# A change to a kernel

A Trainium2 kernel in raw Bass. Each change is traced through the code before it is run; then its result is given, and at the end why.

## The inputs

From the reference program:

~~~python
kernel_name = 'mk_gnn_ffn_d1_gnn_r32_28a0b5'
~~~

The reference program's inputs, by name, type and shape:

~~~text
x: float32 [50000, 256]
src: int32 [50000]
dst: int32 [50000]
L0_gnn_W1_l: float32 [256, 256]
L0_gnn_b1: float32 [256]
L0_gnn_W1_r: float32 [256, 256]
L0_gnn_W2_l: float32 [256, 256]
L0_gnn_b2: float32 [256]
L0_gnn_W2_r: float32 [256, 256]
L0_ffn_attention_mask: float32 [8, 1, 1, 128]
L0_ffn_wr: float32 [256, 1]
L0_ffn_br: float32 [1]
L0_ffn_w1: float32 [256, 1024]
L0_ffn_b1: float32 [1024]
L0_ffn_w2: float32 [1024, 256]
L0_ffn_b2: float32 [256]
~~~

## The kernel

This version passes the check below. Parts that the changes do not touch are left out, as marked.

~~~python
import concourse.bass as bass
from concourse import mybir
from contextlib import ExitStack
def gnn_ffn_kernel(nc, x, src, dst, W1_l, b1, W1_r, W2_l, b2, W2_r, wr, br, F1, fb1, F2, fb2, out):
    fp32, f32r = mybir.dt.float32, mybir.dt.float32r
    i32, u32 = mybir.dt.int32, mybir.dt.uint32
    ALU, ACT, AX = mybir.AluOpType, mybir.ActivationFunctionType, mybir.AxisListType
    ds = bass.ds
    N, D = x.shape
    E = dst.shape[0]
    H = F1.shape[1]
    P = 128
    KD, KH = D // P, H // P
    R, TN = 125, 4
    GN = R * TN
    NG = N // GN
    NE, TE, EC = 100, 5, P
    NT = N // NE
# ... lines 19 to 22 left out
    OCT = 8
    MAIN_OCTS = -(-KSEL // (R * OCT))
    MAIN = MAIN_OCTS * OCT
    REST_OCTS = -(-(KSEL // NC + 1) * (NC - MAIN) // (R * OCT))
    OVER_OCTS = 5
# ... lines 28 to 37 left out
    rest_dram = nc.dram_tensor("rest_rows", [(REST_OCTS + 1) * OCT * R, 2], i32).ap()
    stat_dram = nc.dram_tensor("row_stats", [N, 4], fp32).ap()
    ctx = ExitStack()
    with ctx:
        def sb(name, shape, dt=fp32):
            return ctx.enter_context(nc.sbuf_tensor("sb_" + name, shape, dt))
        def sems(prefix, names):
            return {n: ctx.enter_context(nc.semaphore(prefix + n)) for n in names.split()}
        ident, ones = sb("ident", [P, P]), sb("ones", [P, P])
        ones_r = sb("ones_r", [P, P], f32r)
        iota_n, tile_base = sb("iota_n", [P, GN]), sb("tile_base", [P, NT])
        tri = sb("tri", [R, R])
        col_rank = sb("col_rank", [R, NC])
        lane = sb("lane", [R, 2])
        eps_col = sb("eps_col", [P, 1])
# ... lines 53 to 81 stand in the diff
        XTH, XTL, ATH, ATL = (U[:, n * part:(n + 1) * part].rearrange("p (s k n) -> p s k n", s=2, k=KD)
                              for n in range(4))
        HTH, HTL = (U[:, n * KH * GN:(n + 1) * KH * GN].rearrange("p (h n) -> p h n", h=KH) for n in range(2))
        CTH, CTL = sb("CTH", [P, KD, GN], f32r), sb("CTL", [P, KD, GN], f32r)
        GL = sb("GL", [P, 2, GN])
# ... lines 87 to 104 left out
        near_i, near = sb("near_i", [R, 2], i32), sb("near", [R, 2])
        thr, blk_f, blk_cnt, lo_f = (sb(n, [R, TN]) for n in ("thr", "blk_f", "blk_cnt", "lo_f"))
        blk_u, lo_i = sb("blk_u", [R, TN], u32), sb("lo_i", [R, TN], i32)
# ... lines 108 to 113 left out
        place, place_col = sb("place", [1, NG]), sb("place_col", [NG, 1])
# ... lines 115 to 120 left out
        wx, wxn, wg, wgb = wides(X, 5), wides(XN, 5), wides(G, 6), wides(GB, 6)
        place_at = GB[0:NG].rearrange("p s k d -> p (s k d)")[:, 0:NG]
# ... lines 123 to 131 stand in the diff
        c = sems("c_", "step counted total cand octs over8 over rest_in stat_done stat_out max8 tab8 idx sidx g0 g1 sc0 sc1 "
                       "x2 T hiT loT h1 gelu hhi hlo m2a m2b y")
        ctx.enter_context(nc.allow_non_contiguous_dma(reason="a few columns of the set-up"))
        block = ctx.enter_context(nc.Block())
        def rows_of(t, g):
            return t.rearrange("(g k p) d -> g p k d", k=TN, p=R)[ds(g, 1)].rearrange("g p k d -> (g p) k d")
        SPREAD = 16 * (R // 16)
        def load_rows(eng, tile, rows, done):
            eng.dma_start(tile[0:SPREAD], rows[0:SPREAD]).then_inc(done, 16)
            eng.dma_start(tile[SPREAD:R], rows[SPREAD:R]).then_inc(done, 16)
        def store_rows(eng, rows, tile, done):
            eng.dma_start(rows[0:SPREAD], tile[0:SPREAD]).then_inc(done, 16)
            eng.dma_start(rows[SPREAD:R], tile[SPREAD:R]).then_inc(done, 16)
        def operand(e, n):
            own = (n < KD) == (e is b)
            return own, n % KD, n % KD + (0 if own else KD)
        dst_blk, src_blk = (t.rearrange("(p j) -> p j", p=R) for t in (dst, src))
# ... lines 149 to 161 stand in the diff
            sp.wait_ge(q["ends"], 1)
            sp.dma_start(ends_dram.rearrange("c p -> p c"), run_end[:, :]).then_inc(q["dram_out"], 16)
            sp.wait_ge(q["dram_out"], 16)
            sp.dma_start(run_row[:, :, :], ends_dram[None, :, :]).then_inc(q["ends_in"], 16)
            sp.wait_ge(q["carries"], 1)
# ... lines 167 to 189 stand in the diff
                for j, start in enumerate(starts):
                    sp.dma_start(edge_tab[:, ds(TE * g + j, 1), :].rearrange("p a w -> p (a w)"),
                                 rec[ds(start, EC), :]).then_inc(a[f"rec{s4}"], 16)
            def store_h(g, s):
                sp.wait_ge(a["h"], g + 1)
# ... lines 195 to 215 stand in the diff
            def repair(f, second):
                sp.wait_ge(q["fix_ok"], 1)
                num = sp.value_load(fix_num[0:1, 0:1], min_val=0, max_val=NG)
                with sp.If(num > 0):
                    with sp.Fori(0, num) as k:
# ... lines 221 to 224 left out
                        sp.dma_start(X[0:R, 0], rows_of(x, g)).then_inc(f["rows"], 16)
                        sp.dma_start(XN[0:R, 0], rows_of(h_dram if second else x, g)).then_inc(f["rows"], 16)
# ... lines 227 to 230 left out
                        sp.dma_start(rows_of(out if second else h_dram, g), O[:, 0]).then_inc(f["st"], 16)
# ... lines 232 to 274 left out
            sp.sem_inc(q["waited"], 1)
            with sp.Fori(MAIN_OCTS, octs + 1) as m:
                for w, tab in enumerate((n_tab, q_tab)):
                    rows = rest_dram.rearrange("(m c p) w -> m p c w", c=OCT, p=R)[ds(m - MAIN_OCTS, 1), :, :, w]
                    sp.dma_start(tab[:, ds(OCT * m, OCT)], rows.rearrange("m p c -> (m p) c").bitcast(u32)).then_inc(c["rest_in"], 16)
                sp.wait_ge(c["rest_in"], 32 * (m - (MAIN_OCTS - 1)))
                sp.sem_inc(q["waited"], 1)
        @block.gpsimd
        def _(pool):
            gp = nc.gpsimd
            def wait_apart(done, count):
                pool.wait_ge(done, count)
                gp.tensor_tensor(pool_scrap[:, :], ones[0:1, 0:1], ones[0:1, 0:1], ALU.mult)
# ... lines 288 to 295 stand in the diff
                             pattern=[[1, R]], channel_multiplier=-1)
            gp.memset(ones[:, :], 1.0)
            iota(thr[:, :], [[NE, TN]], 0, NE * TN)
            iota(iota_n[:, :], [[1, GN]], 0, 0)
            iota(tile_base[:, :], [[NE, NT]], 0, 0)
# ... lines 301 to 307 stand in the diff
            gp.dma_start(wr_row[:, :], wr.rearrange("d a -> a d").broadcast_to([R, D])).then_inc(q["bias_ld"], 16)
            gp.dma_start(br_col[:, :], br.rearrange("(a d) -> a d", a=1).broadcast_to([R, 1])).then_inc(q["bias_ld"], 16)
            pool.wait_ge(q["blk_idx"], 1)
            for k in range(TN):
                gp.indirect_dma_start(out=wg[k].bitcast(i32), out_offset=None, in_=dst_blk,
                                      in_offset=bass.IndirectOffsetOnAxis(ap=blk_u[:, k:k + 1], axis=0),
                                      bounds_check=R - 1, oob_is_err=False).then_inc(q["row_in"], 16)
            def fetch(out_t, table, offsets, done):
                for j in range(offsets.shape[1]):
                    gp.indirect_dma_start(out=out_t[:, j], out_offset=None, in_=table,
                                          in_offset=bass.IndirectOffsetOnAxis(ap=offsets[:, j:j + 1], axis=0),
                                          bounds_check=N - 1, oob_is_err=False).then_inc(done, 16)
            def edge_sources(g, s, done):
                gp.tensor_copy(idx[:, s, :], edge_tab[:, ds(TE * g, TE), 0].bitcast(i32)).then_inc(done, 1)
                wait_apart(done, g + 1)
# ... lines 323 to 334 stand in the diff
            def repair(f, second):
                pool.wait_ge(q["fix_ok"], 1)
                num = pool.value_load(fix_num[0:1, 0:1], min_val=0, max_val=NG)
                with pool.If(num > 0):
                    with pool.Fori(0, num) as k:
# ... lines 340 to 342 left out
                        with pool.Fori(0, chunks) as j:
                            pool.wait_ge(f["rec"], 16 * (before + j) + 16)
                            pool.sem_inc(q["waited"], 1)
                            gp.tensor_copy(idx[:, 0, 0:1], fix_rec[:, 0:1].bitcast(i32)).then_inc(f["idx"], 1)
                            pool.wait_ge(f["idx"], before + j + 1)
                            pool.sem_inc(q["waited"], 1)
                            fetch((GB if second else G)[:, 0], h_dram if second else x, idx[:, 0, 0:1], q["fix_ga"])
                            pool.wait_ge(q["fix_ga"], 16)
                            gp.inc_swdge_sem([q["fix_ga"]], [16], mode="sub")
# ... lines 352 to 372 left out
                gp.tensor_copy(iq[:, s, :], q_tab[:, ds(TN * n, TN)]).then_inc(c["idx"], 1)
# ... lines 374 to 411 left out
                        pool.sem_inc(q["waited"], 1)
# ... lines 413 to 430 left out
        def _(dve):
            v = nc.vector
            taken = {}
            def after(ins, on):
                taken[on.name] = taken.get(on.name, 0) + 1
                ins.then_inc(on, 1)
                dve.wait_ge(on, taken[on.name])
            def weight_low(n):
                _, _, at, hi, lo = weights[n]
                dve.wait_ge(q["w_hi"], n + 1)
                after(v.tensor_tensor(lo[:, :, :].rearrange(flat), at, hi[:, :, :].rearrange(flat).bitcast(fp32),
                                      ALU.subtract), q["w_lo"])
            st = q["dve_step"]
# ... lines 444 to 446 left out
            v.memset(eps_col[:, :], EPS)
            v.memset(pad_rec[:, :], 0.0)
# ... lines 449 to 456 stand in the diff
            v.tensor_copy(dst_f, dst_i)
            dve.wait_ge(q["near_in"], 48)
            v.tensor_copy(blk_last[:, :], blk_last_i[:, :]).then_inc(q["blk_last_ok"], 1)
            after(v.tensor_copy(near[:, :], near_i[:, :]), st)
# ... lines 461 to 466 left out
            v.tensor_reduce(run_end[:, 1:2], before, AX.X, ALU.min)
            v.tensor_reduce(run_end[:, 3:4], behind, AX.X, ALU.min)
            v.tensor_tensor(wgb[0][:, 1:EB], dst_f[:, 0:EB - 1], dst_f[:, 1:EB], ALU.is_le)
            after(v.tensor_tensor(wgb[0][:, 0:1], near[:, 0:1], dst_f[:, 0:1], ALU.is_le), st)
# ... lines 471 to 477 stand in the diff
                                accum_out=blk_f[:, k:k + 1])
            after(v.memset(carry_row[:, :, :], 0.0), st)
            after(v.tensor_copy(blk_u[:, :], blk_f[:, :]), q["blk_idx"])
            weight_low(0)
            dve.wait_ge(q["ends_in"], 16)
            v.tensor_tensor_scan(scan_row[:, 0, :], run_row[:, 1, :], run_row[:, 0, :], 0.0, ALU.mult, ALU.add)
            after(v.tensor_tensor_scan(scan_row[:, 1, ::-1], run_row[:, 3, ::-1], run_row[:, 2, ::-1], 0.0,
                                       ALU.mult, ALU.add), st)
            v.tensor_copy(carry_row[:, 0, 1:R], scan_row[:, 0, 0:R - 1])
# ... lines 487 to 498 stand in the diff
            v.tensor_tensor_scan(from_start, before, one, carry_in[:, 0:1], ALU.mult, ALU.add)
            after(v.tensor_tensor_scan(to_end[:, ::-1], behind[:, ::-1], one, carry_in[:, 1:2], ALU.mult, ALU.add), st)
            after(v.scalar_tensor_tensor(deg, from_start, -1.0, to_end, ALU.add, ALU.add), st)
            v.reciprocal(stat[:, :, 2], deg)
# ... lines 503 to 516 stand in the diff
            v.memset(bound[:, NT:NT + 1], float(E))
            v.tensor_copy(bound[:, 0:NT], lo_row[:, :])
            after(v.tensor_reduce(ordered[:, :], run_row[:, 4, :], AX.X, ALU.min), st)
            v.tensor_tensor(tile_cnt[:, :], bound[:, 1:NT + 1], bound[:, 0:NT], ALU.subtract)
            v.tensor_tensor(number, bound[:, TE:NT + 1:TE], bound[:, 0:NT:TE], ALU.subtract)
# ... lines 522 to 536 left out
            after(v.tensor_tensor(place[:, :], key, flag, ALU.mult), q["place"])
# ... lines 538 to 540 left out
            after(v.tensor_scalar(place_at, iota_n[0:NG, 1:NG + 1], place_col[:, 0:1], None, ALU.is_equal), q["place"])
            v.tensor_copy(fix_before[:, :], number)
            v.tensor_copy(fix_num[:, :], fix_sum[:, :])
            dve.wait_ge(q["listed"], 2)
            after(v.tensor_scalar(fix_list[:, :], banks[2][0:1, 0:NG], float(-N), 0.0, ALU.add, ALU.max), st)
            dve.sem_inc(q["fix_ok"], 1)
# ... lines 547 to 549 left out
            def low_parts(g, s, e, blocks):
                for n in blocks:
                    own, d, bank = operand(e, n)
                    hi, lo = (XTH, XTL) if own else (ATH, ATL)
                    dve.wait_ge(e["hi"], 2 * KD * g + n + 1)
                    v.tensor_tensor(lo[:, s, d, :], banks[bank][:, 0:GN], hi[:, s, d, :].bitcast(fp32),
                                    ALU.subtract).then_inc(e["lo"], 1)
            def edge_ends(g, s, e, first):
                if not first:
                    dve.wait_ge(e["A"], KD * (g - 1))
# ... lines 560 to 572 stand in the diff
                for k in range(TN + TE):
                    rows = R if k < TN else P
                    last = v.bn_aggr(MV[0:rows, s, k, :], ST[0:rows, s, k, :])
                last.then_inc(a["aggr"], 1)
            def rstd_a(g, s):
                dve.wait_ge(a["sqrt"], g + 1)
                v.reciprocal(RR[:, s, :], RT[:, s, :]).then_inc(a["rstd"], 1)
                dve.wait_ge(a["rstd"], g + 1)
                v.scalar_tensor_tensor(NMR[:, s, :], MV[:, s, :, 0], -1.0, RR[:, s, :], ALU.mult, ALU.mult).then_inc(a["nmr"], 1)
# ... lines 582 to 607 stand in the diff
                    n[0] += 1
                    assert n[0] <= per
                    ins.then_inc(on, 1)
                    dve.wait_ge(on, base + n[0])
# ... lines 612 to 618 stand in the diff
                    with dve.Fori(0, num) as k:
                        g = dve.value_load(fix_list[0:1, ds(k, 1)], min_val=0, max_val=NG - 1)
                        chunks = dve.value_load(fix_chunks[0:1, ds(g, 1)], min_val=1, max_val=CH_MAX)
                        before = dve.value_load(fix_before[0:1, ds(g, 1)], min_val=0, max_val=NG * CH_MAX)
                        step_, rows_n = counted(f["row_step"], ROW_STEPS * k, ROW_STEPS)
                        step_(v.memset(fix_sums[:, :, :], 0.0))
                        with dve.Fori(0, chunks) as j:
                            chunk, n = counted(f["step"], CHUNK_STEPS * (before + j), CHUNK_STEPS)
                            dve.wait_ge(f["in"], before + j + 1)
                            dve.sem_inc(q["waited"], 1)
                            if not second:
                                chunk(v.bn_stats(ST[:, 0, 0, :], G[:, 0, 0, :]))
                                v.bn_aggr(MV[:, 0, 0, :], ST[:, 0, 0, :]).then_inc(f["aggr"], 1)
                                dve.wait_ge(f["sqrt"], before + j + 1)
# ... lines 633 to 649 left out
                        dve.wait_ge(f["rows"], 32 * k + 32)
                        dve.sem_inc(q["waited"], 1)
                        def stats(aggr_done, sqrt_done, count):
# ... lines 653 to 659 left out
                            step_(v.reciprocal(RR[0:R, 0, 0:TN], RT[0:R, 0, 0:TN]))
                        if not second:
                            stats(f["row_aggr"], f["row_sqrt"], k + 1)
# ... lines 663 to 669 stand in the diff
                        for d in range(KD):
                            last = v.tensor_copy(XTH[:, 0, d, :], banks[d][:, 0:GN])
                        step_(last)
                        for d in range(KD):
                            last = v.tensor_tensor(XTL[:, 0, d, :], banks[d][:, 0:GN], XTH[:, 0, d, :].bitcast(fp32), ALU.subtract)
                        last.then_inc(f["lo"], 1)
                        dve.wait_ge(f["D"], k + 1)
                        for m in range(TN // 2):
                            rows = (X[0:R, 0] if second else O[:, 0])[:, 2 * m:2 * m + 2, :].rearrange("p k d -> p (k d)")
# ... lines 679 to 695 left out
            def x1_b(g, s, turn):
                dve.wait_ge(b["D"], g + 1)
                dve.wait_ge(b[f"x{s}"], 32 * (turn + 1))
                for m in range(TN // 2):
                    rows = X[0:R, s, 2 * m:2 * m + 2, :].rearrange("p k d -> p (k d)")
# ... lines 701 to 768 left out
            hi, lo, above, equal, flip, bits = wxn[0], wxn[1], wxn[2], wxn[3], wxn[4].bitcast(i32), wgb[0].bitcast(i32)
# ... lines 770 to 839 left out
            def next_over(step, m):
                at, done = slice(OCT * m, OCT * m + OCT), 3 * (OVER_OCTS * step + m)
# ... lines 842 to 851 left out
                dve.sem_inc(q["waited"], 1)
# ... lines 853 to 918 left out
                    dve.sem_inc(q["waited"], 1)
# ... lines 920 to 929 left out
        def _(act):
            s_ = nc.scalar
            def high_parts(g, s, e, first, blocks):
                for n in blocks:
                    own, d, bank = operand(e, n)
                    act.wait_ge(e["T" if own else "A"], KD * g + d + 1)
                    if not first and n == 0:
                        act.wait_ge(e["D"], g - 1)
                    s_.activation((XTH if own else ATH)[:, s, d, :], banks[bank][:, 0:GN], ACT.Copy).then_inc(e["hi"], 1)
# ... lines 939 to 957 stand in the diff
                act.wait_ge(a["D"], g + 1)
                if not first:
                    act.wait_ge(a[f"st{s}"], 32 * turn)
                for m in range(TN // 2):
                    last = s_.activation(O[:, s, 2 * m:2 * m + 2, :].rearrange("p k d -> p (k d)"),
                                         banks[4 + 2 * s + m][0:R, :], ACT.Relu)
                last.then_inc(a["h"], 1)
            def load_weight(n):
                w, k, at, _, _ = weights[n]
                if n >= len(convs):
                    act.wait_ge(q["w_lo"], n)
                act.dma_start(at.rearrange("p (k n) -> p k n", k=k), w.rearrange("(k p) n -> p k n", p=P)).then_inc(q["w_ld"], 16)
            for n in range(len(convs)):
                load_weight(n)
            for n, (_, _, at, hi, _) in enumerate(weights):
                if n >= len(convs):
                    load_weight(n)
# ... lines 975 to 1003 stand in the diff
                num = act.value_load(fix_num[0:1, 0:1], min_val=0, max_val=NG)
                with act.If(num > 0):
                    with act.Fori(0, num) as k:
                        if not second:
# ... lines 1008 to 1010 left out
                            with act.Fori(0, chunks) as j:
                                act.wait_ge(f["aggr"], before + j + 1)
                                s_.activation(RT[:, 0, 0:1], MV[:, 0, 0, 1:2], ACT.Sqrt, bias=eps_col[:, 0:1]).then_inc(f["sqrt"], 1)
                        act.wait_ge(f["row_aggr"], k + 1)
                        s_.activation(RT[0:R, 0, 0:TN], MV[0:R, 0, 0:TN, 1], ACT.Sqrt,
                                      bias=eps_col[0:R, 0:1]).then_inc(f["row_sqrt"], 1)
                act.wait_ge(f["done"], 1)
            def base_b(g, s, turn, first):
                act.wait_ge(b["aggr"], g + 1)
# ... lines 1020 to 1023 left out
                for k in range(TN):
                    last = s_.activation(O[:, s, k, :], X[0:R, s, k, :], ACT.Identity, bias=NMR[0:R, s, k:k + 1],
                                         scale=RP[0:R, s, k:k + 1])
# ... lines 1027 to 1052 left out
            def high_c(n, first):
                for d in range(KD):
# ... lines 1055 to 1057 left out
                    s_.activation(CTH[:, d, :], banks[d][:, 0:GN], ACT.Copy).then_inc(c["hiT"], 1)
            def turn_c(n, first):
                for h in range(KH):
# ... lines 1061 to 1063 left out
                    s_.activation(GL[:, h % 2, :], banks[2 + h % 4][:, 0:GN], ACT.Gelu_apprx_tanh,
                                  bias=fb1_col[:, h:h + 1]).then_inc(c["gelu"], 1)
# ... lines 1066 to 1069 left out
            with act.Fori(1, octs) as i:
                turn_c(2 * i, False)
                turn_c(2 * i + 1, False)
        @block.tensor
# ... lines 1074 to 1081 stand in the diff
            t.matmul(banks[2][0:1, 0:NG], lane[0:NG, 0:1], place_at, start=True, stop=True).then_inc(q["listed"], 1)
            pe.wait_ge(q["w_lo"], len(convs))
            def three(o, lh, ll, rh, rl, last, first=False):
                t.matmul(o, lh, rh, start=first, stop=False)
                t.matmul(o, lh, rl, start=False, stop=False)
                return t.matmul(o, ll, rh, start=False, stop=last)
            def transposes(rows, done):
                for d in range(KD):
                    for k in range(TN):
                        last = t.transpose(banks[d][:, R * k:R * k + R], rows[0:R, k, P * d:P * d + P], ident[0:R, 0:R])
                    last.then_inc(done, 1)
            def neighbours(edges, s, done):
                for d in range(KD):
                    for j in range(TE):
                        last = t.matmul(banks[KD + d][:, NE * j:NE * j + NE], edges[:, j, P * d:P * d + P], S[:, s, j, :],
                                        start=True, stop=True)
                    last.then_inc(done, 1)
# ... lines 1099 to 1136 stand in the diff
                    pe.wait_ge(b["lo"], 2 * KD * g - KD)
                transposes(XN[:, s], b["T"])
                pe.wait_ge(b[f"ga{s}"], 16 * TE * (turn + 1))
                pe.wait_ge(b["Sw"], g + 1)
                if not first:
                    pe.wait_ge(b["lo"], 2 * KD * g)
                neighbours(GB[:, s], s, b["A"])
            def outputs_b(g, s, first):
# ... lines 1145 to 1151 stand in the diff
                with pe.If(num > 0):
                    with pe.Fori(0, num) as k:
# ... lines 1154 to 1156 left out
                        with pe.Fori(0, chunks) as j:
                            pe.wait_ge(f["op"], before + j + 1)
                            for d in range(KD + 1):
                                rows = GB[:, 0, 0, P * d:P * d + P] if d < KD else ones[:, :]
                                last = t.matmul(banks[KD + d][:, 0:GN], rows, S[:, 0].rearrange("p k n -> p (k n)"),
                                                start=True, stop=True)
                            last.then_inc(f["sums"], 1)
# ... lines 1164 to 1170 stand in the diff
            inputs_b(0, 0, 0, True)
            for g in range(2):
# ... lines 1173 to 1204 left out
            def turn_c(n, s, first):
                pe.wait_ge(c["loT"], KD * (n + 1))
                for h in range(KH):
# ... lines 1208 to 1210 left out
                    for d in range(KD):
                        at = slice(P * h, P * h + P)
# ... lines 1213 to 1216 left out
                for k in range(TN):
# ... lines 1218 to 1222 left out
                    for h in range(KH):
                        if k == 0:
                            pe.wait_ge(c["hlo"], KH * n + h + 1)
                        at = slice(R * k, R * k + R)
# ... lines 1227 to 1252 left out
~~~

## The check

Each version is built for the chip and then run in the instruction-level simulator with its race detector on. The run must end, and the outputs must be finite and agree with the reference within bounds. A version can fail by a data race, a semaphore race, a deadlock, NaN or inf, wrong values, a read of memory that it has not written, or a refusal by the build. The simulator fills memory that was never written with NaN and refuses most reads of bytes that still belong to an earlier tile.

## Change 1, to the kernel above

~~~diff
--- before.py
+++ after.py
@@ -53,29 +53,31 @@
         pool_scrap, dve_scrap = sb("pool_scrap", [1, 1]), sb("dve_scrap", [1, 1])
         stage = sb("stage", [P, KH * D])
         fb2_row = sb("fb2_row", [R, D])
-        convs = ("w1l", "w1r", "w2l", "w2r")
+        convs = ("w1l", "w2l", "w2r", "w1r")
         w_hi = {n: sb(n + "_hi", [P, KD, D], f32r) for n in convs}
         w_lo = {n: sb(n + "_lo", [P, KD, D], f32r) for n in convs}
         f1_hi, f1_lo = sb("f1_hi", [P, KD, H], f32r), sb("f1_lo", [P, KD, H], f32r)
         f2_hi, f2_lo = sb("f2_hi", [P, KH, D], f32r), sb("f2_lo", [P, KH, D], f32r)
-        bias_in = sb("bias_in", [2, 2, D])
-        bias_h = sb("bias_h", [2, 2, D])
-        bias_hi = sb("bias_hi", [2, 2, D], f32r)
-        bias_r = sb("bias_r", [P, 2, D], f32r)
+        bias_in = sb("bias_in", [2, 1, D])
+        bias_h = sb("bias_h", [2, 1, D])
+        bias_hi = sb("bias_hi", [2, 1, D], f32r)
+        bias_r = sb("bias_r", [P, 1, D], f32r)
+        b1_row, fold = sb("b1_row", [P, D]), sb("fold", [P, D])
         fb1_col = sb("fb1_col", [P, KH])
         wr_row, br_col = sb("wr_row", [R, D]), sb("br_col", [R, 1])
         edge_tab = sb("edge_tab", [P, NT, 4])
         pad_rec = sb("pad_rec", [EC, 4])
         lo_row = sb("lo_row", [1, NT], i32)
         stat = sb("stat", [R, NC, 4])
-        X, XN = sb("X", [P, 2, TN, D]), sb("XN", [P, 2, TN, D])
-        G, GB = sb("G", [P, 2, TE, D]), sb("GB", [P, 2, TE, D])
+        X4, G4 = sb("X", [P, 4, TN, D]), sb("G", [P, 4, TE, D])
+        X, XN, G, GB = X4[:, 0:2], X4[:, 2:4], G4[:, 0:2], G4[:, 2:4]
         O = sb("O", [R, 2, TN, D])
         S = sb("S", [P, 2, TE, NE])
-        idx = sb("idx", [P, 2, TE], u32)
+        idx = sb("idx", [P, 4, TE], u32)
         edge_at = sb("edge_at", [P, 2, TE])
         ST, MV = sb("ST", [P, 2, TN + TE, 6]), sb("MV", [P, 2, TN + TE, 2])
         RT, RR, RP, NMR = (sb(n, [P, 2, TN + TE]) for n in ("RT", "RR", "RP", "NMR"))
+        own_shift = sb("own_shift", [R, 2, TN])
         wdot = sb("wdot", [R, 2, TN])
         U = sb("U", [P, 4 * 2 * KD * GN], f32r)
         part = 2 * KD * GN
@@ -123,9 +125,9 @@
         no_row = wgb[5].bitcast(i32)
         goes_on = XN[0:R].rearrange("p s k d -> p (s k d)")[:, 0:WIDE]
         banks = [ctx.enter_context(nc.psum_tensor(f"ps_{i}", [P, 512], fp32)) for i in range(8)]
-        q = sems("q_", "dst_in src_in near_in pool_step pool_const bias_ld w_ld w_hi w_lo ends dram_out ends_in carries "
-                       "rest_set rest_out fix_ok fix_ga place listed carry_ld blk_last_ok blk_all blk_idx row_in lo_done lo_in rec_done rec_out dve_step near_set waited")
-        a = sems("a_", "x0 x1 rec0 rec1 rec2 rec3 st0 st1 ga0 ga1 idx stats aggr sqrt rstd nmr nme xn gn S T A D hi lo h")
+        q = sems("q_", "w1r dst_in src_in near_in pool_const bias_ld w_ld w_hi w_lo ends dram_out ends_in carries "
+                       "rest_out fix_ok fix_ga place listed carry_ld blk_last_ok blk_all blk_idx row_in lo_in tables rec_out dve_step cleared waited")
+        a = sems("a_", "x0 x1 x2 x3 rec0 rec1 rec2 rec3 st0 st1 ga0 ga1 ga2 ga3 idx stats aggr sqrt rstd nmr nme xn gn S T A D hi lo h")
         fix_names = "done free rec idx in step aggr sqrt op sums rows row_step row_aggr row_sqrt row_in T lo D res st landed"
         fa, fb = sems("fa_", fix_names), sems("fb_", fix_names)
         b = sems("b_", "h0 h1 x0 x1 ga0 ga1 st0 st1 idx S Sw T A D hi lo x1s stats aggr sqrt rstd nmr dot prod tab base")
@@ -149,13 +151,13 @@
         dst_i, src_i = wx[0].bitcast(i32), wx[1].bitcast(i32)
         flat = "p k n -> p (k n)"
         weights = [(w, KD, stage[:, n * KD * D:(n + 1) * KD * D], w_hi[c], w_lo[c])
-                   for n, (c, w) in enumerate(zip(convs, (W1_l, W1_r, W2_l, W2_r)))]
+                   for n, (c, w) in enumerate(zip(convs, (W1_l, W2_l, W2_r, W1_r)))]
         weights += [(F1, KD, stage[:, :], f1_hi, f1_lo), (F2, KH, stage[:, :], f2_hi, f2_lo)]
         @block.sync
         def _(sp):
             sp.dma_start(dst_i, dst_blk).then_inc(q["dst_in"], 16)
             sp.dma_start(src_i, src_blk).then_inc(q["src_in"], 16)
-            sp.wait_ge(q["near_set"], 1)
+            sp.wait_ge(q["cleared"], 2)
             sp.dma_start(near_i[1:R, 0:1], dst_blk[0:R - 1, EB - 1:EB]).then_inc(q["near_in"], 16)
             sp.dma_start(near_i[0:R - 1, 1:2], dst_blk[1:R, 0:1]).then_inc(q["near_in"], 16)
             sp.dma_start(blk_last_i[:, :], dst_blk[:, EB - 1:EB].rearrange("p a -> a p")).then_inc(q["near_in"], 16)
@@ -167,23 +169,23 @@
             sp.dma_start(carry_dram[None, :, :], carry_row[:, :, :]).then_inc(q["dram_out"], 16)
             sp.wait_ge(q["dram_out"], 32)
             sp.dma_start(carry_in[:, :], carry_dram.rearrange("c p -> p c")).then_inc(q["carry_ld"], 16)
-            sp.wait_ge(q["rec_done"], 1)
+            sp.wait_ge(q["tables"], 1)
             sp.dma_start(rec[0:E, :].rearrange("(p j) w -> p j w", p=R), stat[:, :, :]).then_inc(q["rec_out"], 16)
             sp.dma_start(rec[E:E + EC, :], pad_rec[:, :]).then_inc(q["rec_out"], 16)
-            sp.wait_ge(q["rest_set"], 1)
+            sp.wait_ge(q["cleared"], 1)
             sp.dma_start(rest_dram.rearrange("(p a) w -> p (a w)", p=R),
                          no_row[:, 0:2 * (REST_OCTS + 1) * OCT]).then_inc(q["rest_out"], 16)
-            sp.wait_ge(q["lo_done"], 1)
+            sp.wait_ge(q["tables"], 2)
             sp.dma_start(lo_dram.rearrange("(p k) -> p k", k=TN), lo_i[:, :]).then_inc(q["dram_out"], 16)
             sp.wait_ge(q["dram_out"], 48)
             sp.dma_start(lo_row[:, :], lo_dram[None, :]).then_inc(q["lo_in"], 16)
             sp.wait_ge(q["rest_out"], 16)
             sp.wait_ge(q["rec_out"], 32)
             sp.wait_ge(q["lo_in"], 16)
-            def load_x(g, s, first):
-                if not first:
-                    sp.wait_ge(a["xn"], g - 1)
-                load_rows(sp, X[0:R, s], rows_of(x, g), a[f"x{s}"])
+            def load_x(g, s4, first):
+                if not first:
+                    sp.wait_ge(a["T"], KD * (g - 3))
+                load_rows(sp, X4[0:R, s4], rows_of(x, g), a[f"x{s4}"])
             def load_records(g, s4):
                 _, starts = nc.values_load_multi_w_load_instructions(lo_row[0:1, ds(TE * g, TE)], engines=[mybir.EngineType.SP],
                                                                      min_val=0, max_val=E)
@@ -195,21 +197,18 @@
                 store_rows(sp, rows_of(h_dram, g), O[:, s], a[f"st{s}"])
             for g in range(4):
                 load_records(g, g)
-                if g < 2:
-                    load_x(g, g, True)
+                load_x(g, g, True)
             for g in range(4):
-                load_x(g + 2, g % 2, False)
                 if g >= 3:
                     store_h(g - 3, (g - 3) % 2)
+                load_x(g + 4, g, False)
                 load_records(g + 4, g)
             with sp.Fori(1, NG // 4 - 1) as i:
                 for n in range(4):
-                    load_x(4 * i + n + 2, n % 2, False)
-                    store_h(4 * i + n - 3, (n + 1) % 2)
-                    load_records(4 * i + n + 4, n)
+                    store_h(4 * i + (n - 3), (n + 1) % 2)
+                    load_x(4 * i + (n + 4), n, False)
+                    load_records(4 * i + (n + 4), n)
             for g in range(NG - 4, NG + 3):
-                if g + 2 < NG:
-                    load_x(g + 2, g % 2, False)
                 store_h(g - 3, (g - 3) % 2)
             for s in range(2):
                 sp.wait_ge(a[f"st{s}"], 32 * (NG // 2))
@@ -288,8 +287,8 @@
             def iota(t, pattern, base, mult):
                 return gp.iota(t, pattern, base=base, channel_multiplier=mult, allow_small_or_imprecise_dtypes=True)
             gp.memset(ident[:, :], 0.0)
-            gp.memset(tri[:, :], 1.0).then_inc(q["pool_step"], 1)
-            pool.wait_ge(q["pool_step"], 1)
+            gp.memset(tri[:, :], 1.0).then_inc(q["pool_const"], 1)
+            pool.wait_ge(q["pool_const"], 1)
             gp.affine_select(out=ident[:, :], in_=ident[:, :], compare_op=ALU.not_equal, fill=1.0, base=0,
                              pattern=[[-1, P]], channel_multiplier=1)
             gp.affine_select(out=tri[:, :], in_=tri[:, :], compare_op=ALU.is_gt, fill=0.0, base=0,
@@ -301,7 +300,8 @@
             iota(col_rank[:, :], [[-1, NC]], NC, 0)
             iota(lane[:, 0:1], [[0, 1]], N, 1)
             iota(lane[:, 1:2], [[0, 1]], NC, NC).then_inc(q["pool_const"], 1)
-            for n, t in enumerate((b1, b2)):
+            gp.dma_start(b1_row[:, :], b1.rearrange("(a d) -> a d", a=1).broadcast_to([P, D])).then_inc(q["bias_ld"], 16)
+            for n, t in enumerate((b2,)):
                 gp.dma_start(bias_in[:, n, :], t.rearrange("(a d) -> a d", a=1).broadcast_to([2, D])).then_inc(q["bias_ld"], 16)
             gp.dma_start(fb2_row[:, :], fb2.rearrange("(a d) -> a d", a=1).broadcast_to([R, D])).then_inc(q["bias_ld"], 16)
             gp.dma_start(fb1_col[:, :], fb1.rearrange("(h p) -> p h", p=P)).then_inc(q["bias_ld"], 16)
@@ -323,12 +323,13 @@
             def gather_x(g, s4, turn, first):
                 pool.wait_ge(a[f"rec{s4}"], 16 * TE * (turn + 1))
                 if not first:
-                    pool.wait_ge(a["gn"], g - 1)
-                edge_sources(g, s4 % 2, a["idx"])
-                fetch(G[:, s4 % 2], x, idx[:, s4 % 2], a[f"ga{s4 % 2}"])
-            gather_x(0, 0, 0, True)
-            for g in range(1, 4):
-                gather_x(g, g, 0, g < 2)
+                    pool.wait_ge(a["A"], KD * (g - 3))
+                edge_sources(g, s4, a["idx"])
+                fetch(G4[:, s4], x, idx[:, s4], a[f"ga{s4}"])
+            for g in range(4):
+                if g == 2:
+                    pool.wait_ge(q["fix_ok"], 1)
+                gather_x(g, g, 0, True)
             with pool.Fori(1, NG // 4) as i:
                 for s4 in range(4):
                     gather_x(4 * i + s4, s4, i, False)
@@ -449,8 +450,8 @@
             v.memset(wxn[1], 1.0)
             for k in range(TN):
                 v.memset(wg[k].bitcast(i32), N)
-            after(v.memset(no_row, N), q["rest_set"])
-            after(v.memset(near_i[:, :], -1), q["near_set"])
+            after(v.memset(no_row, N), q["cleared"])
+            after(v.memset(near_i[:, :], -1), q["cleared"])
             v.memset(pad_rec[:, 1:2], -FAR)
             dst_f, one, from_start, to_end, deg = wx[2], wxn[1], wxn[2], wxn[3], wxn[4]
             dve.wait_ge(q["dst_in"], 16)
@@ -471,7 +472,7 @@
             after(v.tensor_reduce(run_end[:, 4:5], wgb[0], AX.X, ALU.min), st)
             v.tensor_copy(run_end[:, 0:1], from_start[:, EB - 1:EB])
             after(v.tensor_copy(run_end[:, 2:3], to_end[:, 0:1]), q["ends"])
-            dve.wait_ge(q["pool_const"], 1)
+            dve.wait_ge(q["pool_const"], 2)
             dve.wait_ge(q["blk_all"], 1)
             for k in range(TN):
                 v.tensor_scalar(wgb[k][:, 0:R], banks[0][0:R, 0:R], thr[:, k:k + 1], 0.0, ALU.is_lt, ALU.add,
@@ -487,12 +488,19 @@
             after(v.tensor_copy(carry_row[:, 1, 0:R - 1], scan_row[:, 1, 1:R]), q["carries"])
             dve.wait_ge(q["bias_ld"], 16 * 6)
             v.tensor_copy(ones_r[:, :], ones[:, :])
-            v.tensor_scalar(bias_r[:, :, :].rearrange("p n d -> p (n d)"), iota_n[:, 0:1].broadcast_to([P, 2 * D]), 0.0, None, ALU.mult)
+            v.tensor_scalar(bias_r[:, :, :].rearrange("p n d -> p (n d)"), iota_n[:, 0:1].broadcast_to([P, 1 * D]), 0.0, None, ALU.mult)
             after(v.tensor_copy(bias_hi[:, :, :], bias_in[:, :, :]), st)
             after(v.tensor_tensor(bias_h[:, :, :], bias_in[:, :, :], bias_hi[:, :, :].bitcast(fp32), ALU.subtract), st)
             after(v.tensor_scalar(bias_h[:, :, :], bias_h[:, :, :], ident[0:2, 1:2], None, ALU.mult), st)
             after(v.scalar_tensor_tensor(bias_r[0:2, :, :], bias_hi[:, :, :].bitcast(fp32), ident[0:2, 0:1], bias_h[:, :, :],
                                          ALU.mult, ALU.add), st)
+            dve.wait_ge(q["w1r"], 1)
+            after(v.tensor_tensor(fold[:, :], b1_row[:, :], banks[3][:, 0:D], ALU.subtract), st)
+            w1r_stage = weights[convs.index("w1r")][2]
+            for k in range(KD):
+                part_k = w1r_stage[:, k * D:(k + 1) * D]
+                last = v.scalar_tensor_tensor(part_k, fold[:, :], 1.0 / D, part_k, ALU.mult, ALU.add)
+            last.then_inc(q["w1r"], 1)
             for n in range(1, len(convs)):
                 weight_low(n)
             dve.wait_ge(q["carry_ld"], 16)
@@ -503,14 +511,14 @@
             v.tensor_copy(stat[:, :, 1], dst_f)
             v.memset(stat[:, :, 3], 0.0)
             dve.wait_ge(q["src_in"], 16)
-            after(v.tensor_copy(stat[:, :, 0].bitcast(i32), src_i), q["rec_done"])
+            after(v.tensor_copy(stat[:, :, 0].bitcast(i32), src_i), q["tables"])
             dve.wait_ge(q["row_in"], 16 * TN)
             for k in range(TN):
                 v.tensor_scalar(wgb[k], wg[k].bitcast(i32), thr[:, k:k + 1], 0.0, ALU.is_lt, ALU.add,
                                 accum_out=blk_cnt[:, k:k + 1])
             after(v.tensor_copy(lane_cnt[:, :], ones[0:R, 0:1]), st)
             after(v.scalar_tensor_tensor(lo_f[:, :], blk_f[:, :], float(EB), blk_cnt[:, :], ALU.mult, ALU.add), st)
-            after(v.tensor_copy(lo_i[:, :], lo_f[:, :]), q["lo_done"])
+            after(v.tensor_copy(lo_i[:, :], lo_f[:, :]), q["tables"])
             weight_low(len(convs))
             dve.wait_ge(q["lo_in"], 16)
             flag, first, number, chunk_f, listed, until, key = (t[:, :] for t in grp)
@@ -560,13 +568,14 @@
                 v.scalar_tensor_tensor(S[:, s], iota_n[:, :].rearrange("p (j n) -> p j n", j=TE), tile_base[:, ds(TE * g, 1)],
                                        edge_tab[:, ds(TE * g, TE), 1:2].broadcast_to([P, TE, NE]),
                                        ALU.add, ALU.is_equal).then_inc(e["S"], 1)
-            def stats_a(g, s, turn):
-                dve.wait_ge(a[f"x{s}"], 32 * (turn + 1))
+            def stats_a(g, s4, turn):
+                s = s4 % 2
+                dve.wait_ge(a[f"x{s4}"], 32 * (turn + 1))
                 for k in range(TN):
-                    v.bn_stats(ST[0:R, s, k, :], X[0:R, s, k, :])
-                dve.wait_ge(a[f"ga{s}"], 16 * TE * (turn + 1))
+                    v.bn_stats(ST[0:R, s, k, :], X4[0:R, s4, k, :])
+                dve.wait_ge(a[f"ga{s4}"], 16 * TE * (turn + 1))
                 for j in range(TE):
-                    last = v.bn_stats(ST[:, s, TN + j, :], G[:, s, j, :])
+                    last = v.bn_stats(ST[:, s, TN + j, :], G4[:, s4, j, :])
                 last.then_inc(a["stats"], 1)
                 dve.wait_ge(a["stats"], g + 1)
                 v.memset(dve_scrap[:, :], 0.0)
@@ -582,26 +591,28 @@
                 number = edge_tab[:, ds(TE * g, TE), 2]
                 v.tensor_tensor(RP[:, s, TN:], RR[:, s, TN:], number, ALU.mult)
                 dve.wait_ge(a["nmr"], g + 1)
+                v.tensor_scalar(own_shift[:, s, :], NMR[0:R, s, 0:TN], 1.0, None, ALU.add)
                 v.tensor_tensor(NMR[:, s, TN:], NMR[:, s, TN:], number, ALU.mult).then_inc(a["nme"], 1)
-            def turn_a(g, s, turn, first=False):
-                edge_ends(g + 1, 1 - s, a, first)
-                rstd_a(g + 1, 1 - s)
+            def turn_a(g, s, next_s4=None, next_turn=None, first=False, last=False):
+                if not last:
+                    edge_ends(g + 1, 1 - s, a, first)
+                    rstd_a(g + 1, 1 - s)
                 low_parts(g, s, a, range(2 * KD))
-                stats_a(g + 2, s, turn + 1)
+                if next_s4 is not None:
+                    stats_a(g + 3, next_s4, next_turn)
             stats_a(0, 0, 0)
             rstd_a(0, 0)
             edge_ends(0, 0, a, True)
             stats_a(1, 1, 0)
-            turn_a(0, 0, 0, True)
-            turn_a(1, 1, 0)
-            with dve.Fori(1, NG // 2 - 1) as i:
-                turn_a(2 * i, 0, i)
-                turn_a(2 * i + 1, 1, i)
-            low_parts(NG - 2, 0, a, range(KD))
-            rstd_a(NG - 1, 1)
-            edge_ends(NG - 1, 1, a, False)
-            low_parts(NG - 2, 0, a, range(KD, 2 * KD))
-            low_parts(NG - 1, 1, a, range(2 * KD))
+            stats_a(2, 2, 0)
+            for g in range(4):
+                turn_a(g, g % 2, (g + 3) % 4, (g + 3) // 4, g < 1)
+            with dve.Fori(1, NG // 4 - 1) as i:
+                for n in range(4):
+                    turn_a(4 * i + n, n % 2, (n + 3) % 4, i + (n + 3) // 4)
+            turn_a(NG - 4, 0, 3, NG // 4 - 1)
+            for n in range(3):
+                turn_a(NG - 3 + n, (n + 1) % 2, last=(n == 2))
             def counted(on, base, per):
                 n = [0]
                 def step_(ins):
@@ -612,7 +623,7 @@
                     dve.sem_inc(q["waited"], 1)
                 return step_, n
             def repair(f, second):
-                CHUNK_STEPS, ROW_STEPS = (4 if second else 7), (21 if second else 13)
+                CHUNK_STEPS, ROW_STEPS = (4 if second else 7), (21 if second else 14)
                 dve.wait_ge(q["fix_ok"], 1)
                 num = dve.value_load(fix_num[0:1, 0:1], min_val=0, max_val=NG)
                 with dve.If(num > 0):
@@ -663,7 +674,9 @@
                             for m in range(TN):
                                 last = v.tensor_scalar(XN[0:R, 0, m, :], X[0:R, 0, m, :], MV[0:R, 0, m, 0:1], RR[0:R, 0, m:m + 1],
                                                        ALU.subtract, ALU.mult)
-                            last.then_inc(f["row_in"], 1)
+                            step_(last)
+                            all_rows = XN[0:R, 0].rearrange("p k d -> p (k d)")
+                            v.tensor_scalar(all_rows, all_rows, 1.0, None, ALU.add).then_inc(f["row_in"], 1)
                         else:
                             dve.sem_inc(f["row_in"], 1)
                         dve.wait_ge(f["T"], KD * k + KD)
@@ -939,19 +952,19 @@
             def sqrt_a(g, s):
                 act.wait_ge(a["aggr"], g + 1)
                 s_.activation(RT[:, s, :], MV[:, s, :, 1], ACT.Sqrt, bias=eps_col[:, 0:1]).then_inc(a["sqrt"], 1)
-            def norm_rows(g, s, first):
-                if not first:
-                    act.wait_ge(a["T"], KD * (g - 1))
+            def norm_rows(g, s4):
+                s = s4 % 2
+                act.wait_ge(a["nme"], g + 1)
                 for k in range(TN):
-                    last = s_.activation(XN[0:R, s, k, :], X[0:R, s, k, :], ACT.Identity, bias=NMR[0:R, s, k:k + 1],
-                                         scale=RR[0:R, s, k:k + 1])
+                    rows = X4[0:R, s4, k, :]
+                    last = s_.activation(rows, rows, ACT.Identity, bias=own_shift[:, s, k:k + 1], scale=RR[0:R, s, k:k + 1])
                 last.then_inc(a["xn"], 1)
-            def norm_edges(g, s, first):
+            def norm_edges(g, s4):
+                s = s4 % 2
                 act.wait_ge(a["nme"], g + 1)
-                if not first:
-                    act.wait_ge(a["A"], KD * (g - 1))
                 for j in range(TE):
-                    last = s_.activation(GB[:, s, j, :], G[:, s, j, :], ACT.Identity, bias=NMR[:, s, TN + j:TN + j + 1],
+                    rows = G4[:, s4, j, :]
+                    last = s_.activation(rows, rows, ACT.Identity, bias=NMR[:, s, TN + j:TN + j + 1],
                                          scale=RP[:, s, TN + j:TN + j + 1])
                 last.then_inc(a["gn"], 1)
             def relu_a(g, s, turn, first):
@@ -975,29 +988,31 @@
                     act.wait_ge(q["w_ld"], 16 * (n + 1))
                 else:
                     act.wait_ge(q["w_ld"], 16 * len(convs))
+                    if n == convs.index("w1r"):
+                        act.wait_ge(q["w1r"], 2)
                 s_.activation(hi[:, :, :].rearrange(flat), at, ACT.Copy).then_inc(q["w_hi"], 1)
             sqrt_a(0, 0)
-            norm_edges(0, 0, True)
-            norm_rows(0, 0, True)
+            norm_edges(0, 0)
+            norm_rows(0, 0)
             sqrt_a(1, 1)
-            def turn_a(g, s, turn, stage):
+            def turn_a(g, s4, turn, stage, last=False):
+                s = s4 % 2
                 high_parts(g, s, a, stage < 2, range(2 * KD))
-                norm_edges(g + 1, 1 - s, stage < 1)
-                norm_rows(g + 1, 1 - s, stage < 1)
+                if not last or s4 < 2:
+                    sqrt_a(g + 2, s)
+                if not last or s4 < 3:
+                    norm_edges(g + 1, (s4 + 1) % 4)
+                    norm_rows(g + 1, (s4 + 1) % 4)
                 if stage > 1:
                     relu_a(g - 2, s, turn - 1, stage < 4)
-                sqrt_a(g + 2, s)
             for g in range(4):
-                turn_a(g, g % 2, g // 2, g)
-            with act.Fori(2, NG // 2 - 1) as i:
-                turn_a(2 * i, 0, i, 4)
-                turn_a(2 * i + 1, 1, i, 4)
-            high_parts(NG - 2, 0, a, False, range(2 * KD))
-            norm_edges(NG - 1, 1, False)
-            norm_rows(NG - 1, 1, False)
-            relu_a(NG - 4, 0, NG // 2 - 2, False)
-            high_parts(NG - 1, 1, a, False, range(2 * KD))
-            for g in range(NG - 3, NG):
+                turn_a(g, g, g // 2, g)
+            with act.Fori(1, NG // 4 - 1) as i:
+                for n in range(4):
+                    turn_a(4 * i + n, n, 2 * i + n // 2, 4)
+            for n in range(4):
+                turn_a(NG - 4 + n, n, NG // 2 - 2 + n // 2, 4, True)
+            for g in range(NG - 2, NG):
                 relu_a(g, g % 2, g // 2, False)
             def repair(f, second):
                 act.wait_ge(q["fix_ok"], 1)
@@ -1074,8 +1089,13 @@
         def _(pe):
             t = nc.tensor
             pe.wait_ge(q["blk_last_ok"], 1)
-            pe.wait_ge(q["pool_const"], 1)
+            pe.wait_ge(q["pool_const"], 2)
             t.matmul(banks[0][0:R, 0:R], ones[0:1, 0:R], blk_last[:, :], start=True, stop=True).then_inc(q["blk_all"], 1)
+            pe.wait_ge(q["w_ld"], 16 * len(convs))
+            w1r_stage = weights[convs.index("w1r")][2]
+            for k in range(KD):
+                last = t.matmul(banks[3][:, 0:D], ones[:, :], w1r_stage[:, k * D:(k + 1) * D], start=(k == 0), stop=(k == KD - 1))
+            last.then_inc(q["w1r"], 1)
             pe.wait_ge(q["place"], 1)
             t.matmul(banks[1][0:NG, 0:1], place[:, :], ones[0:1, 0:1], start=True, stop=True).then_inc(q["listed"], 1)
             pe.wait_ge(q["place"], 2)
@@ -1099,38 +1119,42 @@
             def dense(s, bias, wl, wr_, done):
                 for k in range(TN):
                     o = banks[4 + 2 * s + k // 2][0:R, (k % 2) * D:(k % 2) * D + D]
-                    t.matmul(o, ones_r[:, 0:R], bias_r[:, bias, :], start=True, stop=False)
+                    if bias is not None:
+                        t.matmul(o, ones_r[:, 0:R], bias_r[:, bias, :], start=True, stop=False)
                     for d in range(KD):
                         at = slice(R * k, R * k + R)
-                        three(o, XTH[:, s, d, at], XTL[:, s, d, at], w_hi[wr_][:, d, :], w_lo[wr_][:, d, :], False)
+                        three(o, XTH[:, s, d, at], XTL[:, s, d, at], w_hi[wr_][:, d, :], w_lo[wr_][:, d, :], False,
+                              bias is None and d == 0)
                         last = three(o, ATH[:, s, d, at], ATL[:, s, d, at], w_hi[wl][:, d, :], w_lo[wl][:, d, :], d == KD - 1)
                 last.then_inc(done, 1)
-            def inputs_a(g, s, first):
+            def inputs_a(g, s4, first):
+                s = s4 % 2
                 pe.wait_ge(a["gn"], g + 1)
                 pe.wait_ge(a["S"], g + 1)
                 if not first:
                     pe.wait_ge(a["lo"], 2 * KD * g - KD)
-                neighbours(GB[:, s], s, a["A"])
+                neighbours(G4[:, s4], s, a["A"])
                 pe.wait_ge(a["xn"], g + 1)
                 if not first:
                     pe.wait_ge(a["lo"], 2 * KD * g)
-                transposes(XN[:, s], a["T"])
+                transposes(X4[:, s4], a["T"])
             def outputs_a(g, s, first):
                 pe.wait_ge(a["lo"], 2 * KD * (g + 1))
                 if not first:
                     pe.wait_ge(a["h"], g - 1)
-                dense(s, 0, "w1l", "w1r", a["D"])
+                dense(s, None, "w1l", "w1r", a["D"])
             inputs_a(0, 0, True)
-            for g in range(2):
-                inputs_a(g + 1, (g + 1) % 2, False)
-                outputs_a(g, g % 2, True)
-            with pe.Fori(1, NG // 2 - 1) as i:
-                for s in range(2):
-                    inputs_a(2 * i + s + 1, 1 - s, False)
-                    outputs_a(2 * i + s, s, False)
-            inputs_a(NG - 1, 1, False)
-            outputs_a(NG - 2, 0, False)
-            outputs_a(NG - 1, 1, False)
+            for g in range(4):
+                inputs_a(g + 1, (g + 1) % 4, False)
+                outputs_a(g, g % 2, g < 2)
+            with pe.Fori(1, NG // 4 - 1) as i:
+                for n in range(4):
+                    inputs_a(4 * i + (n + 1), (n + 1) % 4, False)
+                    outputs_a(4 * i + n, n % 2, False)
+            for n in range(4):
+                if n < 3:
+                    inputs_a(NG - 3 + n, n + 1, False)
+                outputs_a(NG - 4 + n, n % 2, False)
             def inputs_b(g, s, turn, first):
                 pe.wait_ge(b[f"h{s}"], 32 * (turn + 1))
                 if not first:
@@ -1145,7 +1169,7 @@
                 pe.wait_ge(b["lo"], 2 * KD * (g + 1))
                 if not first:
                     pe.wait_ge(b["x1s"], g - 1)
-                dense(s, 1, "w2l", "w2r", b["D"])
+                dense(s, 0, "w2l", "w2r", b["D"])
             def repair(f, second):
                 pe.wait_ge(q["fix_ok"], 1)
                 num = pe.value_load(fix_num[0:1, 0:1], min_val=0, max_val=NG)
@@ -1164,7 +1188,7 @@
                         pe.wait_ge(f["row_in"], k + 1)
                         transposes(XN[:, 0], f["T"])
                         pe.wait_ge(f["lo"], k + 1)
-                        dense(0, int(second), "w2l" if second else "w1l", "w2r" if second else "w1r", f["D"])
+                        dense(0, 0 if second else None, "w2l" if second else "w1l", "w2r" if second else "w1r", f["D"])
                 pe.wait_ge(f["done"], 1)
             pe.wait_ge(a["h"], NG)
             repair(fa, False)
~~~

### Trace

1. The diff, in order:
   - `convs` puts w1r last. Bias tiles shrink to one row set; `b1_row` and `fold` are new.
   - `X4`/`G4` merge X+XN and G+GB. `idx` gets 4 slots; `own_shift` is new.
   - Semaphores: `w1r`, `tables`, `cleared`, `x2`, `x3`, `ga2`, `ga3` added; five merged away.
   - SP: x loads go four deep, guarded by `a["T"]`.
   - Pool: `pool_const` counts to 2; `gather_x` uses four slots, guarded by `a["A"]`, with a `fix_ok` wait at g == 2.
   - DVE: the fold into staged w1r, `stats_a` three tiles ahead, new loop bounds, ROW_STEPS 14, a +1 in the repair.
   - ACT: in-place norms, `sqrt_a` moved earlier.
   - PE: column sum into banks[3]; `dense` without bias; loops by four.

2. Algebra. PE sums `ones` against both KD = 2 blocks, so banks[3] holds colsum(W) on every partition. `fold` = b1 - colsum. The staged block becomes W + fold/D. Own rows carry xn+1 through `own_shift` = NMR + 1. The product is xn·W + colsum + fold·(sum(xn)+D)/D. A layer-normed row sums to about 0, leaving xn·W + b1. Edges are unshifted and use w1l. The repair adds 1.0 to XN before its w1r product. Values match up to rounding.

3. Weight order. `convs` and `(W1_l, W2_l, W2_r, W1_r)` move together and tiles are looked up by name. ACT waits w1r ≥ 2 only at n = 3. DVE does `weight_low(0)`, then waits w1r ≥ 1, folds, increments to 2, then lows 1..3. PE needs `blk_last_ok`, `pool_const` 2 and `w_ld` 64; the four loads are issued unconditionally. No cycle.

4. Can PE's `w_ld` ≥ 64 be met by a different load? The fifth load waits w_lo ≥ 4, which follows the fold, which follows PE's sum. At most 64 exists before it, so all four loads are needed. The same chain keeps the F1 load from overwriting stage under PE's read.

5. w1r has two incrementers, but DVE adds its 1 only after seeing PE's. `fold` is waited through `after(..., st)` before the next operation reads it. b1_row is covered by `bias_ld` 96: b1, b2, fb2, fb1, wr, br are six. PE later reuses bank 3 in `neighbours`, after w_lo ≥ 4, hence after DVE's bank read.

6. Merged counters. `cleared`: no_row gives 1, near_i gives 2; SP waits 2, then 1. `tables`: stat 1, lo_i 2, waits 1 then 2. All increments come from DVE with a wait after each. `pool_const`: tri gives 1, the last iota 2; printed cross-engine waits say 2. Any wait in left-out lines cannot be judged.

7. Bias geometry. `bias_in` [2,1,D] is filled at n = 0 by b2 and `dense(s, 0, "w2l", ...)` reads `bias_r[:, 0]`. With bias None, `three(..., False, d == 0)` sets start on the first matmul of each half bank. The k = 1 start clears the bits of the shared bank, but k = 0's sum is complete and is not added to again, so its data stays, since the Trainium skill's PSUM page says that only bits are cleared.

8. Are set-up scratches in XN and GB dead when slots 2 and 3 fill? `from_start`, `to_end`, `one`, `deg` precede `tables` 1, and SP passes `rec_out` 32 before load_x. `no_row` (GB) is read by the rest DMA, closed by `rest_out` 16. wgb counting precedes `tables` 2 and `lo_in`. `place_at` is written later, in G4 slot 2, and PE reads it for the `listed` matmul. Pool's `wait_ge(q["fix_ok"], 1)` at g == 2 follows DVE's `listed` ≥ 2. That closes it.

9. Slot reuse. load_x(4) waits T ≥ KD·1: transposes of tile 0 done. gather_x(4) waits A ≥ KD: neighbours of tile 0 done. Generally tile g waits for g-4. Stats and the in-place norm precede those PE reads through `nme`, `xn` and `gn`. idx[s4] is read by a gather that finished before A. `x{s4}` and `ga{s4}` have one load in flight between waits of 32 and 16·TE per turn.

10. Small tables, two slots. Does `rstd_a(g+1)` overwrite RR, NMR or own_shift while ACT norms tile g-1? It waits sqrt ≥ g+2. `sqrt_a(g+1)` sits in ACT turn g-1, behind norm(g-1) of turn g-2, and the skill's PSUM page calls the ScalarE queue strict FIFO. For g = 1: sqrt(2) follows norm(0). RT[s] at sqrt(g+2) waits aggr ≥ g+3, which DVE raises in turn g-1 after rstd(g). MV at stats(g+3) follows rstd(g+1), which waited sqrt(g+1). ACT reads own_shift only after `nme`, issued behind it on DVE.

11. Deadlock, middle tile g. DVE edge_ends(g+1) wants A of g-1. rstd(g+1) wants ACT turn g-1. low(g) wants high(g), which wants PE inputs(g) and D ≥ g-1, both earlier on PE. stats(g+3) wants load_x and gather after tile g-1's PE reads, behind store_h(g-4), whose relu is in ACT turn g-2. ACT sqrt(g+2) wants DVE turn g-1; norm(g+1) wants rstd(g+1), ahead of low(g). PE inputs(g+1) wants norm(g+1) and low(g). Every edge points backwards.

12. Ends.
   - DVE: prologue stats 0..2; g = 0..3 add 3..6, with g = 1 using slot 0, turn 1. The loop reaches NG-2 and `turn_a(NG-4, 0, 3, NG//4-1)` adds NG-1. The three tail turns do edges NG-2 and NG-1, then none.
   - ACT: tail sqrt for s4 < 2 gives NG-2, NG-1; norms for s4 < 3 end at NG-1. Relus reach NG-3 and the last two follow, with turn g//2.
   - PE: tail inputs NG-3..NG-1 in slots 1..3, outputs NG-4..NG-1.
   - SP: loads end at NG-1, stores run NG-7..NG-1. Relu turn 2i+n//2-1 matches tile (g-2)//2, so st waits fit.

13. Does the repair's extra `step_` overrun? It adds one to 13, giving 14; `assert n[0] <= per` matches if 13 was exact, and part of that body is left out. XN[0:R, 0] merges k and d contiguously. SP waits all `st` counts before the repair.

14. Space: four bias tiles lose 1 KiB each, two 1 KiB tiles are added, idx and own_shift are tiny. Semaphores grow by two net. The column sum is fp32 into 256 columns, half a bank. Both are legal.

15. Weighing. No printed line gives a fault. The riskiest access is the gather into G4 slot 2 over `place_at`, closed by Pool's `fix_ok` wait. A smaller risk is rounding from the folded bias moving a later row selection. Forecast: the version should pass.

Verdict before the run: it passes the check (chance of passing: 85 in 100).

### Result

The version passed the check. It also gave the right result on a Trainium2 chip.

## Why change 1 passed

A near version failed with a data race:

~~~text
RaceCondition: Single-core race (core 0)
WRITE(sb_idx) without proper synchronization with prior op READ(sb_idx) that updates a_ga0 to 16, but this WRITE only waited on a_ga0 >= 0.
Prior Instruction I-1736 :  PL DMACopy out=[dt.float32@sb_G_set:[[5120, 128], [1, 256]]] in=[dt.float32@in_x_set:[[256, 50000], [1, 256]], dt.uint32@sb_idx_set:[[10, 128], [1, 1]], R[Pool_val_49999_1734]] queue=qPoolDynamic mode=Copy oob_is_err=False cce_op=AluOpType.bypass single_packet=False ant_dge_precooked=False  update:S[a_ga0]+=16
[cut]
~~~

From that version to this one:

~~~diff
--- before.py
+++ after.py
@@ -74,5 +74,5 @@
         O = sb("O", [R, 2, TN, D])
         S = sb("S", [P, 2, TE, NE])
-        idx = sb("idx", [P, 2, TE], u32)
+        idx = sb("idx", [P, 4, TE], u32)
         edge_at = sb("edge_at", [P, 2, TE])
         ST, MV = sb("ST", [P, 2, TN + TE, 6]), sb("MV", [P, 2, TN + TE, 2])
@@ -325,7 +325,9 @@
                 if not first:
                     pool.wait_ge(a["A"], KD * (g - 3))
-                edge_sources(g, s4 % 2, a["idx"])
-                fetch(G4[:, s4], x, idx[:, s4 % 2], a[f"ga{s4}"])
+                edge_sources(g, s4, a["idx"])
+                fetch(G4[:, s4], x, idx[:, s4], a[f"ga{s4}"])
             for g in range(4):
+                if g == 2:
+                    pool.wait_ge(q["fix_ok"], 1)
                 gather_x(g, g, 0, True)
             with pool.Fori(1, NG // 4) as i:
~~~

The easiest place to break is the first trip of `gather_x`. Slots 0 to 3 all run with `first=True`, so none waits on `a["A"]`. In the near version `edge_sources(g, s4 % 2, a["idx"])` made gather 2 rewrite the index slot of gather 0.

`wait_apart` waits only for the copy that fills `idx`, not for the indirect DMA that reads it. The message shows exactly this: a WRITE of `sb_idx` that waited only on `a_ga0 >= 0`, against the READ by I-1736, which raises `a_ga0` to 16. The writing instruction is not named, but the next copy into the index slot of gather 0 is gather 2's `tensor_copy`, and it has no wait on the gather.

With `idx = sb("idx", [P, 4, TE], u32)` and `idx[:, s4]`, the first four gathers use separate slots. Slot 0 is rewritten at g = 4, after `a["A"]` reaches KD. That follows `gn`, `nme` and `stats_a`'s wait for `a["ga0"]` at 16 * TE. The deciding rule is the message's: a write must be ordered after the DMA's read, here through its completion semaphore.

The added `fix_ok` wait covers a second reuse. `place_at` lies in G4 slot 2, and `fix_ok` follows `listed` reaching 2, hence PE's read. The shown message does not reach that pair; no run of a version lacking only this wait is shown.

The trace in hindsight. The forecast was right. Step 9 decided the index slots ("idx[s4] is read by a gather that finished before A") and step 8 the `place_at` overlap. Step 9 argued the reuse from tile 4 on; the unguarded first trip, where the near version failed, rests only on step 1's "`idx` gets 4 slots". Step 13 rested partly on left-out repair lines, step 6 left waits in unseen lines open, and step 15's rounding worry was a guess. The pass settles these for the checked inputs: no assert fired in the build, and no wrong values came out, on the chip as well.

To carry over. When a gather pipeline gets deeper, check that the index tile has as many slots as there are first-trip gathers issued without a guard, because waiting for the index copy does not order the DMA that reads it. Check also which set-up views lie in the data slots that the deeper pipeline now fills early.
